# Transformer decoder layer with fp8-rounded attention and a ternary feed-forward block

A Trainium2 kernel in Tile, and a series of changes to it. Each change is traced through the code, then its result is given.

The kernel keeps sixteen row tiles `xt` of 128 by 512 F32 values in SBUF and passes them through three stages, each with its own pools. The first stage runs self-attention for each of the four batches, adds the residual and normalises the rows. The second stage takes the batches in pairs: `quantise_batch` builds one `qa` tile per batch, and `attend` runs for each of eight head groups, with the group's weights loaded once for both batches. The third stage turns the feed-forward weights into ternary BF16 tiles, quantises each row tile to integers, and runs the gated up and down products. The tensor engine does the products and transposes through PSUM, the vector, scalar and GpSimd engines do the arithmetic, and the dependencies between tile accesses and the slots of each tag order the work.

## The inputs

The reference program's inputs, by name, type and shape:

~~~text
x: float32 [4, 512, 512]
ctx_2048: float32 [4, 64, 512]
L0_attn_Wq: float32 [512, 512]
L0_attn_Wk: float32 [512, 512]
L0_attn_Wv: float32 [512, 512]
L0_attn_Wo: float32 [512, 512]
L0_xattn_ln_w: float32 [512]
L0_xattn_ln_b: float32 [512]
L0_xattn_wq: float32 [2048, 512]
L0_xattn_wq_scale: float32 []
L0_xattn_q_in_scale: float32 [512]
L0_xattn_wqx: float32 [2048, 512]
L0_xattn_wqx_scale: float32 []
L0_xattn_qx_in_scale: float32 [512]
L0_xattn_wk: float32 [1024, 512]
L0_xattn_wk_scale: float32 []
L0_xattn_k_in_scale: float32 [512]
L0_xattn_wv: float32 [1024, 512]
L0_xattn_wv_scale: float32 []
L0_xattn_v_in_scale: float32 [512]
L0_xattn_w_kv_x: float32 [2048, 512]
L0_xattn_qln_w: float32 [128]
L0_xattn_qln_b: float32 [128]
L0_xattn_kln_w: float32 [128]
L0_xattn_kln_b: float32 [128]
L0_xattn_qxln_w: float32 [128]
L0_xattn_qxln_b: float32 [128]
L0_xattn_kxln_w: float32 [128]
L0_xattn_kxln_b: float32 [128]
L0_xattn_wproj: float32 [512, 4096]
L0_xattn_proj_w_scale: float32 []
L0_xattn_proj_in_scale: float32 []
L0_xattn_proj_smooth: float32 [4096]
L0_ffn_w_gate_up: float32 [4096, 512]
L0_ffn_w_down: float32 [512, 2048]
~~~

## The kernel

This version passes the check below.

~~~python
import math
from contextlib import ExitStack
import concourse.bass as bass
import concourse.tile as tile
from concourse import mybir
from concourse._compat import with_exitstack
from concourse.masks import make_identity
F32 = mybir.dt.float32
BF16 = mybir.dt.bfloat16
U16 = mybir.dt.uint16
AF = mybir.ActivationFunctionType
ALU = mybir.AluOpType
AX = mybir.AxisListType
PSUM = bass.MemoryType.PSUM
P = 128
B, S, C = 4, 512, 512
SC = 64
NT = B * S // P
TPB = S // P
KC = C // P
G, HPG, D = 8, 2, 128
NH = G * HPG
F = 2048
FC = F // P
EPS = 1e-5
RND = 1.5 * 2.0**23
LN_W, LN_B = 0, 4
IN_SCALE = 8
SMOOTH = 24
QLN_W, QLN_B, QXLN_W, QXLN_B, KLN_W, KLN_B, KXLN_W, KXLN_B = range(56, 64)
NPAR = 64
WQ_S, WQX_S, WK_S, WV_S, PW_S, PIN_S = range(6)
Q0, QX0, K0, V0, NQKV = 0, 256, 512, 640, 768
@with_exitstack
def decoder_layer(
    ctx: ExitStack,
    tc: tile.TileContext,
    x: bass.AP,
    ctxT: bass.AP,
    wq1: bass.AP,
    wk1: bass.AP,
    wv1: bass.AP,
    wo1: bass.AP,
    wqkv: bass.AP,
    wkvx: bass.AP,
    wproj: bass.AP,
    wgu: bass.AP,
    wdn: bass.AP,
    par: bass.AP,
    scal: bass.AP,
    out: bass.AP,
):
    nc = tc.nc
    nc.scalar.preload_act_table_set("natural_log_exp_and_others")
    const = ctx.enter_context(tc.tile_pool(name="const", bufs=1))
    small = ctx.enter_context(tc.tile_pool(name="small", bufs=6))
    xres = ctx.enter_context(tc.tile_pool(name="xres", bufs=1))
    ident = const.tile([P, P], F32, name="ident")
    make_identity(nc, ident)
    eps_t = const.tile([P, 1], F32, name="eps_t")
    nc.gpsimd.memset(eps_t, EPS)
    xt = [xres.tile([P, C], F32, name=f"x{t}", tag=f"x{t}") for t in range(NT)]
    def newton_rstd(y, v):
        n = v.shape[1]
        t = small.tile([P, n], F32, name="rs_t", tag=f"rs_t{n}")
        nc.scalar.activation(y, v, AF.Ln)
        nc.scalar.activation(y, y, AF.Exp, scale=-0.5)
        nc.vector.tensor_tensor(t, y, y, ALU.mult)
        nc.vector.scalar_tensor_tensor(t, t, -0.5, v, ALU.mult, ALU.mult)
        nc.vector.scalar_tensor_tensor(y, t, 1.5, y, ALU.add, ALU.mult)
    def ln_stats(src, n, width):
        st = small.tile([P, n, 6], F32, name="ln_st", tag=f"ln_st{n}")
        mv = small.tile([P, n, 2], F32, name="ln_mv", tag=f"ln_mv{n}")
        for j in range(n):
            nc.vector.bn_stats(st[:, j, :], src[j])
            nc.vector.bn_aggr(mv[:, j, :], st[:, j, :])
        return mv
    def ln_rstd(mv, n):
        v = small.tile([P, n], F32, name="ln_v", tag=f"ln_v{n}")
        y = small.tile([P, n], F32, name="ln_y", tag=f"ln_y{n}")
        nc.vector.tensor_scalar(v, mv[:, :, 1], EPS, None, ALU.add)
        newton_rstd(y, v)
        return y
    def layernorm(tiles, dsts):
        n = len(tiles)
        mv = ln_stats(tiles, n, C)
        y = ln_rstd(mv, n)
        for j in range(n):
            nc.vector.tensor_scalar(
                dsts[j], tiles[j], mv[:, j, 0:1], y[:, j : j + 1], ALU.subtract, ALU.mult
            )
    def transpose4(dst, src, idn):
        for c in range(4):
            nc.tensor.transpose(dst[:, c, :], src[:, c * P : (c + 1) * P], idn)
    with tc.tile_pool(name="wA", bufs=1) as wA, tc.tile_pool(name="actA", bufs=2) as actA, tc.tile_pool(
        name="psA", bufs=6, space=PSUM
    ) as psA, tc.tile_pool(name="psAt", bufs=2, space=PSUM) as psAt:
        w1 = []
        for i in range(TPB):
            nc.sync.dma_start(xt[i], x[i * P : (i + 1) * P, :])
        for name, src in (("wq1", wq1), ("wk1", wk1), ("wv1", wv1), ("wo1", wo1)):
            w = wA.tile([P, KC, C], F32, name=name, tag=name)
            nc.sync.dma_start(w, src.rearrange("(c p) f -> p c f", p=P))
            w1.append(w)
        w_q, w_k, w_v, w_o = w1
        for t in range(TPB, NT):
            nc.sync.dma_start(xt[t], x[t * P : (t + 1) * P, :])
        par_t = const.tile([P, NPAR], F32, name="par_t")
        nc.sync.dma_start(par_t, par)
        scal_t = const.tile([P, 6], F32, name="scal_t")
        nc.sync.dma_start(scal_t, scal.broadcast_to([P, 6]))
        for b in range(B):
            xb = xt[b * TPB : (b + 1) * TPB]
            xT = actA.tile([P, KC, S], F32, name="xT")
            for i in range(TPB):
                pt = psAt.tile([P, 4, P], F32, name="ptA")
                transpose4(pt, xb[i], ident)
                nc.vector.tensor_copy(xT[:, :, i * P : (i + 1) * P], pt)
            q1 = actA.tile([P, TPB, C], F32, name="q1")
            k1 = actA.tile([P, TPB, C], F32, name="k1")
            for w, dst in ((w_q, q1), (w_k, k1)):
                for i in range(TPB):
                    ps = psA.tile([P, C], F32, name="psA_")
                    for c in range(KC):
                        nc.tensor.matmul(
                            ps, lhsT=xT[:, c, i * P : (i + 1) * P], rhs=w[:, c, :],
                            start=(c == 0), stop=(c == KC - 1),
                        )
                    nc.scalar.copy(dst[:, i, :], ps)
            vT = actA.tile([P, KC, S], F32, name="vT")
            for f in range(KC):
                ps = psA.tile([P, C], F32, name="psA_")
                for c in range(KC):
                    nc.tensor.matmul(
                        ps, lhsT=w_v[:, c, f * P : (f + 1) * P], rhs=xT[:, c, :],
                        start=(c == 0), stop=(c == KC - 1),
                    )
                nc.scalar.copy(vT[:, f, :], ps)
            a1 = actA.tile([P, KC, C], F32, name="a1")
            for e in range(KC):
                ps = psA.tile([P, C], F32, name="psA_")
                for i in range(TPB):
                    nc.tensor.matmul(
                        ps, lhsT=q1[:, i, e * P : (e + 1) * P], rhs=k1[:, i, :],
                        start=(i == 0), stop=(i == TPB - 1),
                    )
                nm = small.tile([P, 1], F32, name="nm")
                rs = small.tile([P, 1], F32, name="rsum")
                nc.vector.tensor_reduce(nm, ps, AX.X, ALU.max)
                nc.vector.tensor_scalar(nm, nm, -0.25, None, ALU.mult)
                nc.scalar.activation(a1[:, e, :], ps, AF.Exp, bias=nm, scale=0.25, accum_out=rs)
                nc.vector.reciprocal(rs, rs)
                nc.gpsimd.tensor_scalar(a1[:, e, :], a1[:, e, :], rs, 1.0, ALU.mult, ALU.mult)
            m1 = actA.tile([P, KC, C], F32, name="m1")
            for f in range(KC):
                ps = psA.tile([P, C], F32, name="psA_")
                for e in range(KC):
                    nc.tensor.matmul(
                        ps, lhsT=a1[:, e, f * P : (f + 1) * P], rhs=w_o[:, e, :],
                        start=(e == 0), stop=(e == KC - 1),
                    )
                nc.scalar.copy(m1[:, f, :], ps)
            for i in range(TPB):
                ps = psA.tile([P, C], F32, name="psA_")
                for f in range(KC):
                    nc.tensor.matmul(
                        ps, lhsT=vT[:, f, i * P : (i + 1) * P], rhs=m1[:, f, :],
                        start=(f == 0), stop=(f == KC - 1),
                    )
                nc.vector.tensor_tensor(xb[i], ps, xb[i], ALU.add)
            layernorm(xb, xb)
    inv_t = const.tile([P, SMOOTH + 2 * NH - IN_SCALE], F32, name="inv_t")
    nc.vector.reciprocal(inv_t, par_t[:, IN_SCALE : SMOOTH + 2 * NH])
    ws_t = const.tile([P, 5], F32, name="ws_t")
    for j, i in enumerate((WQ_S, WQ_S, WQX_S, WQX_S, WK_S)):
        nc.vector.tensor_copy(ws_t[:, j : j + 1], scal_t[:, i : i + 1])
    ws2_t = const.tile([P, 5], F32, name="ws2_t")
    nc.vector.tensor_tensor(ws2_t, ws_t, ws_t, ALU.mult)
    psc_t = const.tile([P, 1], F32, name="psc_t")
    nc.vector.tensor_tensor(
        psc_t, scal_t[:, PIN_S : PIN_S + 1], scal_t[:, PW_S : PW_S + 1], ALU.mult
    )
    sm_scale = 1.0 / math.sqrt(D)
    with ExitStack() as st:
        pool = lambda name, bufs, **kw: st.enter_context(tc.tile_pool(name=name, bufs=bufs, **kw))
        quants = pool("quants", 2)
        wts = pool("wts", 1)
        hat = pool("hat", 2)
        row = pool("row", 6)
        vals = pool("vals", 2)
        prob = pool("prob", 2)
        probT = pool("probT", 2)
        cross = pool("cross", 2)
        tmp = pool("tmp", 2)
        cat = pool("cat", 5)
        ps_mm = pool("ps_mm", 4, space=PSUM)
        ps_t = pool("ps_t", 2, space=PSUM)
        ps_s = pool("ps_s", 2, space=PSUM)
        def fp8_quant(dst, src, inv, mul=None):
            y = tmp.tile([P, S], BF16, name="fq_y")
            m = tmp.tile([P, S], BF16, name="fq_m")
            t = tmp.tile([P, S], F32, name="fq_t")
            nc.scalar.activation(y, src, AF.Copy, scale=inv)
            nc.vector.tensor_scalar(y, y, 448.0, -448.0, ALU.min, ALU.max)
            nc.vector.tensor_scalar(
                m.bitcast(U16), y.bitcast(U16), 0x7F80, None, ALU.bitwise_and
            )
            nc.vector.tensor_scalar(m, m, 2.0**-6, 1.5 * 2.0**20, ALU.max, ALU.mult)
            nc.vector.tensor_tensor(t, y, m, ALU.add)
            if mul is None:
                nc.vector.tensor_tensor(dst, t, m, ALU.subtract)
            else:
                nc.vector.tensor_tensor(t, t, m, ALU.subtract)
                nc.scalar.activation(dst, t, AF.Copy, scale=mul)
        def softmax_rows(p, ps):
            nm = small.tile([P, 1], F32, name="nm")
            rs = small.tile([P, 1], F32, name="rsum")
            nc.vector.tensor_reduce(nm, ps, AX.X, ALU.max)
            nc.vector.tensor_scalar(nm, nm, -sm_scale, None, ALU.mult)
            nc.scalar.activation(p, ps, AF.Exp, bias=nm, scale=sm_scale, accum_out=rs)
            nc.vector.reciprocal(rs, rs)
            nc.gpsimd.tensor_scalar(p, p, rs, 1.0, ALU.mult, ALU.mult)
        def quantise_batch(b):
            xb = xt[b * TPB : (b + 1) * TPB]
            xh = [row.tile([P, C], F32, name="xh", tag="row") for _ in range(TPB)]
            layernorm(xb, xh)
            qa = quants.tile([P, 4, KC, S], F32, name="qa")
            for c in range(KC):
                pt = ps_t.tile([P, 4, P], F32, name="pt")
                for i in range(TPB):
                    nc.tensor.transpose(pt[:, i, :], xh[i][:, c * P : (c + 1) * P], ident)
                ln = cat.tile([P, S], F32, name="lnT", tag="cat")
                nc.scalar.activation(
                    ln, pt.rearrange("p i s -> p (i s)"), AF.Identity,
                    scale=par_t[:, LN_W + c : LN_W + c + 1], bias=par_t[:, LN_B + c : LN_B + c + 1],
                )
                for w in range(4):
                    i = 4 * w + c
                    fp8_quant(
                        qa[:, w, c, :], ln, inv_t[:, i : i + 1],
                        par_t[:, IN_SCALE + i : IN_SCALE + i + 1],
                    )
            return qa
        def affine_T(dst, pt, w, b):
            nc.scalar.activation(
                dst, pt, AF.Identity, scale=par_t[:, w : w + 1], bias=par_t[:, b : b + 1]
            )
        def attend(b, bi, qa, cT, wg, wkv, wp, g):
            pk = ps_mm.tile([P, S], F32, name="pk", tag="mm")
            for c in range(KC):
                nc.tensor.matmul(
                    pk[:, : 2 * D], lhsT=cT[:, c, bi, :], rhs=wkv[:, c, :],
                    start=(c == 0), stop=(c == KC - 1),
                )
            mv = ln_stats([pk[:, :D]], 1, D)
            y = ln_rstd(mv, 1)
            kx = cross.tile([P, D], F32, name="kx")
            nc.vector.tensor_scalar(kx, pk[:, :D], mv[:, 0, 0:1], y, ALU.subtract, ALU.mult)
            vx = cross.tile([P, D], F32, name="vx")
            nc.scalar.copy(vx, pk[:, D : 2 * D])
            val = vals.tile([P, TPB, D], F32, name="val")
            qT = [row.tile([P, S], F32, name="qT", tag="row") for _ in range(5)]
            ptr = []
            xns = []
            for i in range(TPB):
                ts = slice(i * P, (i + 1) * P)
                pa = ps_mm.tile([P, S], F32, name="pa", tag="mm")
                pb = ps_mm.tile([P, S], F32, name="pb", tag="mm")
                for ps, w, at, n, src in (
                    (pa, 0, 0, 256, Q0), (pa, 1, 256, 256, QX0),
                    (pb, 2, 0, 128, K0), (pb, 3, 128, 128, V0),
                ):
                    for c in range(KC):
                        nc.tensor.matmul(
                            ps[:, at : at + n], lhsT=qa[:, w, c, ts], rhs=wg[c][:, src : src + n],
                            start=(c == 0), stop=(c == KC - 1),
                        )
                blocks = [pa[:, j * D : (j + 1) * D] for j in range(4)] + [pb[:, :D]]
                mv = ln_stats(blocks, 5, D)
                v = small.tile([P, 5], F32, name="qk_v")
                y = small.tile([P, 5], F32, name="qk_y")
                nc.vector.tensor_tensor(v, mv[:, :, 1], ws2_t, ALU.mult)
                nc.vector.tensor_scalar(v, v, EPS, None, ALU.add)
                newton_rstd(y, v)
                nc.vector.tensor_tensor(y, y, ws_t, ALU.mult)
                xn = hat.tile([P, 5, D], F32, name="xn")
                for j in range(5):
                    nc.vector.tensor_scalar(
                        xn[:, j, :], blocks[j], mv[:, j, 0:1], y[:, j : j + 1],
                        ALU.subtract, ALU.mult,
                    )
                nc.scalar.activation(
                    val[:, i, :], pb[:, D : 2 * D], AF.Copy, scale=scal_t[:, WV_S : WV_S + 1]
                )
                pt = ps_t.tile([P, 4, P], F32, name="pt")
                for j in range(4):
                    nc.tensor.transpose(pt[:, j, :], xn[:, j, :], ident)
                for j in range(4):
                    w, bb = ((QLN_W, QLN_B), (QXLN_W, QXLN_B))[j // 2]
                    affine_T(qT[j][:, ts], pt[:, j, :], w, bb)
                pt2 = ps_t.tile([P, 4, P], F32, name="pt2", tag="pt")
                nc.tensor.transpose(pt2[:, 0, :], xn[:, 4, :], ident)
                affine_T(qT[4][:, ts], pt2[:, 0, :], KLN_W, KLN_B)
            kT = qT[4]
            pt = ps_t.tile([P, 4, P], F32, name="pt")
            nc.tensor.transpose(pt[:, 0, :], kx, ident)
            kxT = cross.tile([P, P], F32, name="kxT")
            affine_T(kxT, pt[:, 0, :], KXLN_W, KXLN_B)
            cq = []
            def finish_head(po, col):
                q = cat.tile([P, S], F32, name="cq", tag="cat")
                fp8_quant(q, po, inv_t[:, SMOOTH - IN_SCALE + col : SMOOTH - IN_SCALE + col + 1])
                cq.append(q)
            for h in range(HPG):
                pT = probT.tile([P, TPB, S], F32, name="pT")
                for i in range(TPB):
                    ps = ps_s.tile([P, S], F32, name="ps")
                    nc.tensor.matmul(
                        ps, lhsT=qT[h][:, i * P : (i + 1) * P], rhs=kT, start=True, stop=True
                    )
                    p = prob.tile([P, S], F32, name="p")
                    softmax_rows(p, ps)
                    pt = ps_t.tile([P, 4, P], F32, name="pt")
                    transpose4(pt, p, ident)
                    nc.scalar.copy(pT[:, :, i * P : (i + 1) * P], pt)
                po = ps_mm.tile([P, S], F32, name="po", tag="mm")
                for c in range(TPB):
                    nc.tensor.matmul(
                        po, lhsT=val[:, c, :], rhs=pT[:, c, :], start=(c == 0), stop=(c == TPB - 1)
                    )
                finish_head(po, g * HPG + h)
            ps = ps_s.tile([P, TPB, HPG, SC], F32, name="psx", tag="ps")
            for i in range(TPB):
                for h in range(HPG):
                    nc.tensor.matmul(
                        ps[:, i, h, :], lhsT=qT[2 + h][:, i * P : (i + 1) * P], rhs=kxT[:, :SC],
                        start=True, stop=True,
                    )
            mx = small.tile([P, TPB * HPG], F32, name="mx")
            rs = small.tile([P, TPB * HPG], F32, name="rsx")
            p3 = prob.tile([P, TPB * HPG, SC], F32, name="p3", tag="p")
            ps3 = ps.rearrange("p i h t -> p (i h) t")
            nc.vector.tensor_reduce(mx, ps3, AX.X, ALU.max)
            nc.vector.tensor_tensor(
                p3, ps3, mx.unsqueeze(2).broadcast_to([P, TPB * HPG, SC]), ALU.subtract
            )
            nc.scalar.activation(p3, p3, AF.Exp, scale=sm_scale)
            nc.vector.tensor_reduce(rs, p3, AX.X, ALU.add)
            nc.vector.reciprocal(rs, rs)
            nc.vector.tensor_tensor(
                p3, p3, rs.unsqueeze(2).broadcast_to([P, TPB * HPG, SC]), ALU.mult
            )
            pt = ps_t.tile([P, 4, P], F32, name="pt")
            transpose4(pt, p3.rearrange("p a t -> p (a t)"), ident)
            pxT = cross.tile([P, S], F32, name="pxT", bufs=1)
            nc.vector.tensor_copy(pxT, pt.rearrange("p i s -> p (i s)"))
            for h in range(HPG):
                po = ps_mm.tile([P, S], F32, name="po", tag="mm")
                hs = slice(h * SC, (h + 1) * SC)
                nc.tensor.matmul(po, lhsT=vx[hs, :], rhs=pxT[hs, :], start=True, stop=True)
                finish_head(po, NH + g * HPG + h)
            for i in range(TPB):
                pp = ps_mm.tile([P, C], F32, name="pp", tag="mm")
                for j in range(4):
                    nc.tensor.matmul(
                        pp, lhsT=cq[j][:, i * P : (i + 1) * P], rhs=wp[:, j, :],
                        start=(j == 0), stop=(j == 3),
                    )
                xi = xt[b * TPB + i]
                nc.vector.scalar_tensor_tensor(xi, pp, psc_t, xi, ALU.mult, ALU.add)
        for pair in range(2):
            bs = (2 * pair, 2 * pair + 1)
            qas = [quantise_batch(b) for b in bs]
            cT = wts.tile([P, KC, 2, 2 * SC], F32, name="cT")
            nc.sync.dma_start(cT, ctxT[pair])
            for g in range(G):
                wg = []
                for c in range(KC):
                    w = wts.tile([P, NQKV], F32, name="wg", bufs=6)
                    nc.sync.dma_start(w, wqkv[g, :, c, :])
                    wg.append(w)
                wkv = wts.tile([P, KC, 2 * D], F32, name="wkv")
                nc.sync.dma_start(wkv, wkvx[g])
                wp = wts.tile([P, 4, C], F32, name="wp")
                nc.sync.dma_start(wp, wproj[g])
                for bi, b in enumerate(bs):
                    attend(b, bi, qas[bi], cT, wg, wkv, wp, g)
            for b in bs:
                xb = xt[b * TPB : (b + 1) * TPB]
                layernorm(xb, xb)
    with ExitStack() as st:
        pool = lambda name, bufs, **kw: st.enter_context(tc.tile_pool(name=name, bufs=bufs, **kw))
        wf = pool("wf", 1)
        wraw = pool("wraw", 8)
        act = pool("act", 2)
        ps_h = pool("ps_h", 4, space=PSUM)
        ps_f = pool("ps_f", 2, space=PSUM)
        ps_d = pool("ps_d", 2, space=PSUM)
        ident_h = wf.tile([P, P], BF16, name="ident_h")
        nc.vector.tensor_copy(ident_h, ident)
        ones = wf.tile([P, P], F32, name="ones")
        nc.vector.memset(ones, 1.0)
        def ternary(chunks, name, count):
            n = len(chunks)
            part = wf.tile([P, n], F32, name=f"{name}_part")
            raw = []
            for j, src in enumerate(chunks):
                r = wraw.tile([P, 2048], F32, name="raw")
                (nc.sync if j % 2 == 0 else nc.scalar).dma_start(r, src)
                nc.vector.tensor_reduce(
                    part[:, j : j + 1], r, AX.X, ALU.add, apply_absolute_value=True
                )
                raw.append(r)
            tot = wf.tile([P, 1], F32, name=f"{name}_tot")
            nc.vector.tensor_reduce(tot, part, AX.X, ALU.add)
            pm = ps_d.tile([P, C], F32, name="pm", tag="pd")
            nc.tensor.matmul(pm[:, 0:1], lhsT=ones, rhs=tot, start=True, stop=True)
            sc = wf.tile([P, 1], F32, name=f"{name}_sc")
            nc.vector.tensor_scalar(sc, pm[:, 0:1], 1.0 / count, EPS, ALU.mult, ALU.max)
            inv = wf.tile([P, 1], F32, name=f"{name}_inv")
            nc.vector.reciprocal(inv, sc)
            tern = []
            for j, r in enumerate(raw):
                t = wf.tile([P, 2048], BF16, name=f"{name}_t{j}")
                nc.vector.tensor_scalar(r, r, inv, 1.0, ALU.mult, ALU.min)
                nc.vector.tensor_scalar(r, r, -1.0, RND, ALU.max, ALU.add)
                nc.vector.tensor_scalar(t, r, RND, None, ALU.subtract)
                tern.append(t)
            return tern, sc
        gu, gu_s = ternary([wgu[j] for j in range(8)], "gu", 2 * F * C)
        dn, dn_s = ternary([wdn[j] for j in range(4)], "dn", F * C)
        def int8_rows(src, r, n, name, w_scale):
            mx = small.tile([P, 1], F32, name=f"{name}_mx")
            sc = small.tile([P, 1], F32, name=f"{name}_sc")
            ds = small.tile([P, 1], F32, name=f"{name}_ds")
            nc.vector.tensor_reduce(mx, src, AX.X, ALU.max, apply_absolute_value=True)
            nc.vector.tensor_scalar(mx, mx, EPS, None, ALU.max)
            nc.vector.reciprocal(sc, mx)
            nc.vector.tensor_scalar(sc, sc, 127.0, None, ALU.mult)
            nc.vector.reciprocal(ds, sc)
            nc.vector.tensor_tensor(ds, ds, w_scale, ALU.mult)
            xi = act.tile([P, n], BF16, name=f"{name}_i")
            nc.vector.tensor_scalar(r, src, sc, RND, ALU.mult, ALU.add)
            nc.vector.tensor_scalar(xi, r, RND, 127.0, ALU.subtract, ALU.min)
            return xi, ds
        for b in range(B):
            for t in range(b * TPB, (b + 1) * TPB):
                xi, ds = int8_rows(xt[t], act.tile([P, C], F32, name="xr"), C, "xi", gu_s)
                pt = ps_f.tile([P, 4, P], BF16, name="ptf")
                transpose4(pt, xi, ident_h)
                xiT = act.tile([P, KC, P], BF16, name="xiT")
                nc.scalar.copy(xiT, pt)
                h = act.tile([P, F], F32, name="h")
                for j in range(4):
                    pg = ps_h.tile([P, C], F32, name="pg", tag="ph")
                    pu = ps_h.tile([P, C], F32, name="pu", tag="ph")
                    for ps, w in ((pg, gu[2 * j]), (pu, gu[2 * j + 1])):
                        for c in range(KC):
                            nc.tensor.matmul(
                                ps, lhsT=xiT[:, c, :], rhs=w[:, c * C : (c + 1) * C],
                                start=(c == 0), stop=(c == KC - 1),
                            )
                    hj = h[:, j * C : (j + 1) * C]
                    nc.scalar.activation(hj, pg, AF.Silu, scale=ds)
                    nc.vector.scalar_tensor_tensor(hj, pu, ds, hj, ALU.mult, ALU.mult)
                hi, ds2 = int8_rows(h, h, F, "hi", dn_s)
                hiT = act.tile([P, FC, P], BF16, name="hiT")
                for j in range(4):
                    pt = ps_f.tile([P, 4, P], BF16, name="ptf")
                    transpose4(pt, hi[:, j * C : (j + 1) * C], ident_h)
                    nc.scalar.copy(hiT[:, 4 * j : 4 * j + 4, :], pt)
                pd = ps_d.tile([P, C], F32, name="pd", tag="pd")
                for f in range(FC):
                    nc.tensor.matmul(
                        pd, lhsT=hiT[:, f, :], rhs=dn[f // 4][:, (f % 4) * C : (f % 4 + 1) * C],
                        start=(f == 0), stop=(f == FC - 1),
                    )
                nc.vector.scalar_tensor_tensor(xt[t], pd, ds2, xt[t], ALU.mult, ALU.add)
            xb = xt[b * TPB : (b + 1) * TPB]
            layernorm(xb, xb)
            for i, t in enumerate(range(b * TPB, (b + 1) * TPB)):
                nc.sync.dma_start(out[t * P : (t + 1) * P, :], xb[i])
def _layout(i):
    import numpy as np
    def a(name):
        return np.asarray(i[name])
    def xa(name):
        return a("L0_xattn_" + name)
    def cols(v):
        return v.reshape(-1, P).T
    def heads(w, n):
        return w.reshape(G, n, KC, P).transpose(0, 3, 2, 1)
    cx = a("ctx_2048").reshape(2, 2, SC, KC, P).transpose(0, 4, 3, 1, 2)
    kvx = xa("w_kv_x").reshape(2, G * D, C)
    gu = a("L0_ffn_w_gate_up").reshape(2, 4, 512, KC, P).transpose(1, 0, 4, 3, 2)
    arrays = {
        "x": a("x").reshape(B * S, C),
        "ctxT": np.concatenate([cx, cx], axis=-1),
        "wq1": a("L0_attn_Wq"),
        "wk1": a("L0_attn_Wk"),
        "wv1": a("L0_attn_Wv"),
        "wo1": a("L0_attn_Wo"),
        "wqkv": np.concatenate(
            [heads(xa("wq"), HPG * D), heads(xa("wqx"), HPG * D), heads(xa("wk"), D), heads(xa("wv"), D)],
            axis=-1,
        ),
        "wkvx": np.concatenate([heads(kvx[0], D), heads(kvx[1], D)], axis=-1),
        "wproj": xa("wproj").reshape(C, 2, G, HPG, D).transpose(2, 4, 1, 3, 0).reshape(G, P, 4, C),
        "wgu": gu.reshape(8, P, KC * 512),
        "wdn": a("L0_ffn_w_down").reshape(C, 4, 4, P).transpose(1, 3, 2, 0).reshape(4, P, 4 * C),
        "par": np.concatenate(
            [
                cols(xa(n))
                for n in (
                    "ln_w", "ln_b", "q_in_scale", "qx_in_scale", "k_in_scale", "v_in_scale",
                    "proj_smooth", "qln_w", "qln_b", "qxln_w", "qxln_b", "kln_w", "kln_b",
                    "kxln_w", "kxln_b",
                )
            ],
            axis=1,
        ),
        "scal": np.stack(
            [
                xa(n).reshape(())
                for n in ("wq_scale", "wqx_scale", "wk_scale", "wv_scale", "proj_w_scale", "proj_in_scale")
            ]
        ).reshape(1, 6),
    }
    return {k: np.ascontiguousarray(v) for k, v in arrays.items()}
def kernel(**inputs):
    import concourse.bacc as _bacc
    from concourse.bass_utils import run_bass_kernel_spmd as _run
    nc = _bacc.Bacc("TRN2", target_bir_lowering=False, num_devices=1)
    arrays = {f"in_{k}_dram": v for k, v in _layout(inputs).items()}
    args = [
        nc.dram_tensor(name, v.shape, mybir.dt.from_np(v.dtype), kind="ExternalInput").ap()
        for name, v in arrays.items()
    ]
    args.append(nc.dram_tensor("out_0_dram", (B * S, C), F32, kind="ExternalOutput").ap())
    with tile.TileContext(nc) as tc:
        decoder_layer(tc, *args)
    r = _run(nc, [arrays], core_ids=[0])
    return r.results[0]["out_0_dram"].reshape(B, S, C)
~~~

## The check

Each version is built for the chip and then run in the instruction-level simulator with its race detector on. The run must end, and the outputs must be finite and agree with the reference within bounds. A version can fail by a data race (a PSUM bank conflict among them), a semaphore race, a deadlock, NaN or inf, wrong values, a read of memory that it has not written, or a refusal by the build. The simulator fills memory that was never written with NaN and refuses most reads of bytes that still belong to an earlier tile. Tile gives a tile its slot at its first write; tiles of one tag take their slots in the order in which the code first writes them, while other ready work may be reordered; a deadlock over slots is found when the kernel is built.

## Change 1, to the kernel above

~~~diff
--- before.py
+++ after.py
@@ -368,9 +368,9 @@
                     )
                 xi = xt[b * TPB + i]
                 nc.vector.scalar_tensor_tensor(xi, pp, psc_t, xi, ALU.mult, ALU.add)
+        qas = {b: quantise_batch(b) for b in range(2)}
         for pair in range(2):
             bs = (2 * pair, 2 * pair + 1)
-            qas = [quantise_batch(b) for b in bs]
             cT = wts.tile([P, KC, 2, 2 * SC], F32, name="cT")
             nc.sync.dma_start(cT, ctxT[pair])
             for g in range(G):
@@ -384,7 +384,9 @@
                 wp = wts.tile([P, 4, C], F32, name="wp")
                 nc.sync.dma_start(wp, wproj[g])
                 for bi, b in enumerate(bs):
-                    attend(b, bi, qas[bi], cT, wg, wkv, wp, g)
+                    attend(b, bi, qas[b], cT, wg, wkv, wp, g)
+                    if g == G - 1 and b + 2 < B:
+                        qas[b + 2] = quantise_batch(b + 2)
             for b in bs:
                 xb = xt[b * TPB : (b + 1) * TPB]
                 layernorm(xb, xb)
@@ -400,6 +402,8 @@
         nc.vector.tensor_copy(ident_h, ident)
         ones = wf.tile([P, P], F32, name="ones")
         nc.vector.memset(ones, 1.0)
+        nrnd = wf.tile([P, 1], F32, name="nrnd")
+        nc.vector.memset(nrnd, -RND)
         def ternary(chunks, name, count):
             n = len(chunks)
             part = wf.tile([P, n], F32, name=f"{name}_part")
@@ -407,9 +411,13 @@
             for j, src in enumerate(chunks):
                 r = wraw.tile([P, 2048], F32, name="raw")
                 (nc.sync if j % 2 == 0 else nc.scalar).dma_start(r, src)
-                nc.vector.tensor_reduce(
-                    part[:, j : j + 1], r, AX.X, ALU.add, apply_absolute_value=True
-                )
+                if j % 2 == 0:
+                    nc.vector.tensor_reduce(
+                        part[:, j : j + 1], r, AX.X, ALU.add, apply_absolute_value=True
+                    )
+                else:
+                    mag = act.tile([P, 2048], F32, name="mag", tag="h")
+                    nc.scalar.activation(mag, r, AF.Abs, accum_out=part[:, j : j + 1])
                 raw.append(r)
             tot = wf.tile([P, 1], F32, name=f"{name}_tot")
             nc.vector.tensor_reduce(tot, part, AX.X, ALU.add)
@@ -424,7 +432,7 @@
                 t = wf.tile([P, 2048], BF16, name=f"{name}_t{j}")
                 nc.vector.tensor_scalar(r, r, inv, 1.0, ALU.mult, ALU.min)
                 nc.vector.tensor_scalar(r, r, -1.0, RND, ALU.max, ALU.add)
-                nc.vector.tensor_scalar(t, r, RND, None, ALU.subtract)
+                nc.scalar.activation(t, r, AF.Identity, bias=nrnd)
                 tern.append(t)
             return tern, sc
         gu, gu_s = ternary([wgu[j] for j in range(8)], "gu", 2 * F * C)
~~~

The change quantises batches 0 and 1 before the pair loop, quantises each batch `b + 2` right after `attend` finishes batch `b`, and moves part of the `ternary` work to the scalar engine. Two things are to be checked: whether each new `qa` takes a `quants` slot whose last reader is already issued, and whether `mag` can share tag `h` in `act` with the later `h` tiles.

`quants` has 2 buffers, and `qa` is its only tag. In the pass `g` = 7 of pair 0 the code order is `attend` of batch 0, `quantise_batch(2)`, `attend` of batch 1, `quantise_batch(3)`. The third `qa` takes the slot of batch 0, whose last reader is the `attend` just before it; the fourth takes that of batch 1, likewise. The rows they read are `xt[8]` to `xt[15]`, while pair 0 writes only `xt[0]` to `xt[7]`. `qas[b]` names the matching batch in both pairs.

`mag` and `h` are both 2048 F32 values, 8 KiB, so tag `h` keeps its size and its 2 slots. Each of the six `mag` tiles has one access, its `AF.Abs` write, so its slot returns without waiting on later code, and all six precede the first `h`. Each sum lands in its own odd column of `part`. `r` holds `RND` plus -1, 0 or 1, so adding `nrnd` is exact. The Trainium skill, page "ScalarE: Activation LUTs", puts identity and abs in every table set.

Verdict: it passes the check.

Result: the version passed the check.

## Change 2, on top of change 1

~~~diff
--- before.py
+++ after.py
@@ -451,43 +451,49 @@
             nc.vector.tensor_scalar(r, src, sc, RND, ALU.mult, ALU.add)
             nc.vector.tensor_scalar(xi, r, RND, 127.0, ALU.subtract, ALU.min)
             return xi, ds
-        for b in range(B):
-            for t in range(b * TPB, (b + 1) * TPB):
-                xi, ds = int8_rows(xt[t], act.tile([P, C], F32, name="xr"), C, "xi", gu_s)
+        def ffn_up(t):
+            xi, ds = int8_rows(xt[t], act.tile([P, C], F32, name="xr"), C, "xi", gu_s)
+            pt = ps_f.tile([P, 4, P], BF16, name="ptf")
+            transpose4(pt, xi, ident_h)
+            xiT = act.tile([P, KC, P], BF16, name="xiT")
+            nc.scalar.copy(xiT, pt)
+            h = act.tile([P, F], F32, name="h")
+            for j in range(4):
+                pg = ps_h.tile([P, C], F32, name="pg", tag="ph")
+                pu = ps_h.tile([P, C], F32, name="pu", tag="ph")
+                for ps, w in ((pg, gu[2 * j]), (pu, gu[2 * j + 1])):
+                    for c in range(KC):
+                        nc.tensor.matmul(
+                            ps, lhsT=xiT[:, c, :], rhs=w[:, c * C : (c + 1) * C],
+                            start=(c == 0), stop=(c == KC - 1),
+                        )
+                hj = h[:, j * C : (j + 1) * C]
+                nc.scalar.activation(hj, pg, AF.Silu, scale=ds)
+                nc.vector.scalar_tensor_tensor(hj, pu, ds, hj, ALU.mult, ALU.mult)
+            return int8_rows(h, h, F, "hi", dn_s)
+        def ffn_down(t, hi, ds):
+            hiT = act.tile([P, FC, P], BF16, name="hiT")
+            for j in range(4):
                 pt = ps_f.tile([P, 4, P], BF16, name="ptf")
-                transpose4(pt, xi, ident_h)
-                xiT = act.tile([P, KC, P], BF16, name="xiT")
-                nc.scalar.copy(xiT, pt)
-                h = act.tile([P, F], F32, name="h")
-                for j in range(4):
-                    pg = ps_h.tile([P, C], F32, name="pg", tag="ph")
-                    pu = ps_h.tile([P, C], F32, name="pu", tag="ph")
-                    for ps, w in ((pg, gu[2 * j]), (pu, gu[2 * j + 1])):
-                        for c in range(KC):
-                            nc.tensor.matmul(
-                                ps, lhsT=xiT[:, c, :], rhs=w[:, c * C : (c + 1) * C],
-                                start=(c == 0), stop=(c == KC - 1),
-                            )
-                    hj = h[:, j * C : (j + 1) * C]
-                    nc.scalar.activation(hj, pg, AF.Silu, scale=ds)
-                    nc.vector.scalar_tensor_tensor(hj, pu, ds, hj, ALU.mult, ALU.mult)
-                hi, ds2 = int8_rows(h, h, F, "hi", dn_s)
-                hiT = act.tile([P, FC, P], BF16, name="hiT")
-                for j in range(4):
-                    pt = ps_f.tile([P, 4, P], BF16, name="ptf")
-                    transpose4(pt, hi[:, j * C : (j + 1) * C], ident_h)
-                    nc.scalar.copy(hiT[:, 4 * j : 4 * j + 4, :], pt)
-                pd = ps_d.tile([P, C], F32, name="pd", tag="pd")
-                for f in range(FC):
-                    nc.tensor.matmul(
-                        pd, lhsT=hiT[:, f, :], rhs=dn[f // 4][:, (f % 4) * C : (f % 4 + 1) * C],
-                        start=(f == 0), stop=(f == FC - 1),
-                    )
-                nc.vector.scalar_tensor_tensor(xt[t], pd, ds2, xt[t], ALU.mult, ALU.add)
-            xb = xt[b * TPB : (b + 1) * TPB]
-            layernorm(xb, xb)
-            for i, t in enumerate(range(b * TPB, (b + 1) * TPB)):
-                nc.sync.dma_start(out[t * P : (t + 1) * P, :], xb[i])
+                transpose4(pt, hi[:, j * C : (j + 1) * C], ident_h)
+                nc.scalar.copy(hiT[:, 4 * j : 4 * j + 4, :], pt)
+            pd = ps_d.tile([P, C], F32, name="pd", tag="pd")
+            for f in range(FC):
+                nc.tensor.matmul(
+                    pd, lhsT=hiT[:, f, :], rhs=dn[f // 4][:, (f % 4) * C : (f % 4 + 1) * C],
+                    start=(f == 0), stop=(f == FC - 1),
+                )
+            nc.vector.scalar_tensor_tensor(xt[t], pd, ds, xt[t], ALU.mult, ALU.add)
+            if t % TPB == TPB - 1:
+                ts = range(t - TPB + 1, t + 1)
+                layernorm([xt[i] for i in ts], [xt[i] for i in ts])
+                for i in ts:
+                    nc.sync.dma_start(out[i * P : (i + 1) * P, :], xt[i])
+        ready = ffn_up(0)
+        for t in range(NT):
+            following = ffn_up(t + 1) if t + 1 < NT else None
+            ffn_down(t, *ready)
+            ready = following
 def _layout(i):
     import numpy as np
     def a(name):
~~~

The change splits the feed-forward loop into `ffn_up` and `ffn_down`, and issues `ffn_up(t + 1)` ahead of `ffn_down(t)`. Two things are to be checked: whether the `hi` and `ds` tiles of row `t` keep their slots until `ffn_down(t)` has read them, and whether the slots of `act`, `ps_f` and `ps_h` can be granted in the new order of first writes.

`hi` is the tile `hi_i` of `act`, with 2 slots, and `ds` is `hi_ds` of `small`, with 6. `ffn_up(t + 1)` writes its own `hi_i` and `hi_ds` while row t's are still unread. `ffn_down(t, *ready)` comes next and holds the readers of row t's pair: 16 transposes of `hi` and the closing `scalar_tensor_tensor`. Row t + 2 is first written in the next trip, behind those readers. Two of each are live, against 2 and 6 slots.

The new order of `ptf` is one in `ffn_up(t + 1)`, then four in `ffn_down(t)`. Each is read by the `nc.scalar.copy` that follows its transposes, so with 2 slots a request waits only on earlier code. `ph`, with 4 slots, serves `ffn_up` alone, and every `pg` and `pu` is consumed in its own `j`. `xr`, `xi_i`, `xiT` and `h` end inside `ffn_up`, and `hiT` inside `ffn_down`. `ffn_up(t + 1)` reads `xt[t + 1]`, which `ffn_down(t)` does not touch; the `layernorm` covers four rows whose `ffn_up` and residual adds precede it.

Verdict: it passes the check.

Result: the version passed the check.

## Change 3, to the kernel above

~~~diff
--- before.py
+++ after.py
@@ -368,9 +368,9 @@
                     )
                 xi = xt[b * TPB + i]
                 nc.vector.scalar_tensor_tensor(xi, pp, psc_t, xi, ALU.mult, ALU.add)
+        qas = {b: quantise_batch(b) for b in range(2)}
         for pair in range(2):
             bs = (2 * pair, 2 * pair + 1)
-            qas = [quantise_batch(b) for b in bs]
             cT = wts.tile([P, KC, 2, 2 * SC], F32, name="cT")
             nc.sync.dma_start(cT, ctxT[pair])
             for g in range(G):
~~~

The change moves the calls of `quantise_batch` ahead of the pair loop, where they run for batches 0 and 1 and fill a dictionary `qas`. Two things are to be checked: whether `qas[bi]` holds the quantised rows of batch `b` in every pass of the pair loop, and whether both `qa` tiles keep their `quants` slots until their last `attend` has read them.

`qas` is filled once, by `range(2)`, with keys 0 and 1, and `quantise_batch` is called for no other batch. The call in the loop is `attend(b, bi, qas[bi], cT, wg, wkv, wp, g)`, where `bi` counts 0 and 1 inside each pair. In pair 0, `bs` is (0, 1), so `bi` equals `b` and the tiles match. In pair 1, `bs` is (2, 3) while `bi` is again 0 and 1, so batch 2 reads the rows of batch 0 and batch 3 those of batch 1.

Inside `attend`, `qa` is the source of all four products with `wg`, for all eight groups. The context `cT` comes from `ctxT[pair]`, and the residual goes to `xt[b * TPB + i]`. Pair 1 therefore adds attention computed from another batch's rows to its own rows, in all eight tiles of batches 2 and 3.

The slots hold. `quants` has 2 buffers, only two `qa` tiles are ever written, and both stay until pair 1 has read them. No access is out of order; half of the output carries wrong values.

Verdict: it gives wrong values.

Result: the version gave wrong values.

~~~text
output 0 (4, 512, 512): relative error 8.335e-02 (under 2e-2 is asked for); farthest at (3, 352, 84): 2.6565983295440674 for 3.2989180088043213
~~~

## Change 4, to the kernel above

~~~diff
--- before.py
+++ after.py
@@ -391,7 +391,7 @@
     with ExitStack() as st:
         pool = lambda name, bufs, **kw: st.enter_context(tc.tile_pool(name=name, bufs=bufs, **kw))
         wf = pool("wf", 1)
-        wraw = pool("wraw", 8)
+        wraw = pool("wraw", 1)
         act = pool("act", 2)
         ps_h = pool("ps_h", 4, space=PSUM)
         ps_f = pool("ps_f", 2, space=PSUM)
~~~

The change lowers the buffer count of the `wraw` pool, which holds the raw weight chunks in `ternary`, from 8 to 1. Two things are to be checked: whether each `raw` tile can get a slot when its load is issued, given the readers of earlier chunks that come later in the code, and whether the rounding loop reads every chunk's own weights.

With one buffer, tag `raw` has one slot. `ternary` appends every `r` to `raw`, and the rounding loop after the statistics reads and rewrites them all. So chunk 0 of `gu` takes the slot at its load and keeps it until the rounding loop's `nc.vector.tensor_scalar(t, r, RND, None, ALU.subtract)` has read it.

That step waits on a chain. The rounding of chunk 0 needs `inv`; `inv` needs `sc`; `sc` needs the matmul into `pm`; the matmul needs `tot`; and `tot` reduces all eight columns of `part`. Column 1 is written by the `tensor_reduce` of chunk 1, which needs the `dma_start` of chunk 1. That load is the first write of the second `raw` tile and needs the only slot. The slot is held by chunk 0, whose release needs the rounding: one slot, two tiles wanted, and the circle is closed.

The rounding loop would not read another chunk's weights, because no load may overwrite a tile whose readers are outstanding. The loop is never reached, and the feed-forward rows behind it have no `gu` weights.

Verdict: it deadlocks.

Result: the version deadlocked.

~~~text
DeadlockException: Deadlock detected!
Tile raw_18418 (needed by I-18419, InstDMACopy from kernel.py::409) is waiting for a slot of tag 'raw' (without tag= or offset=, a tile's tag is its name) of pool 'wraw' (bufs=1); all of that tag's slots are held by raw_18415.
Tile xi_i_18898 (needed by I-18900, InstTensorScalarPtr from kernel.py::444) is waiting for a slot of tag 'xi_i' (without tag= or offset=, a tile's tag is its name) of pool 'act' (bufs=2); all of that tag's slots are held by xi_i_18650, xi_i_18774.
Tile xr_19163 (needed by I-19174, InstTensorScalarPtr from kernel.py::443) is waiting for a slot of tag 'xr' (without tag= or offset=, a tile's tag is its name) of pool 'act' (bufs=2); all of that tag's slots are held by xr_18888, xr_19039.
[cut]
~~~

## Change 5, to the kernel above

~~~diff
--- before.py
+++ after.py
@@ -405,7 +405,7 @@
             part = wf.tile([P, n], F32, name=f"{name}_part")
             raw = []
             for j, src in enumerate(chunks):
-                r = wraw.tile([P, 2048], F32, name="raw")
+                r = wraw.tile([P, 2048], F32, name=f"{name}_raw{j}")
                 (nc.sync if j % 2 == 0 else nc.scalar).dma_start(r, src)
                 nc.vector.tensor_reduce(
                     part[:, j : j + 1], r, AX.X, ALU.add, apply_absolute_value=True
~~~

The change gives every raw weight chunk in `ternary` its own tile name, and so its own tag, in the `wraw` pool. Two things are to be checked: whether the `wraw` pool with its twelve tags at 8 buffers each fits in SBUF beside `wf`, `act` and `xres`, and whether each tile in `raw` still holds its chunk when the rounding loop reads it.

A tile without `tag=` uses its name as its tag. The name is now `f"{name}_raw{j}"`, and `ternary` is called with 8 chunks under `gu` and 4 under `dn`. `wraw` therefore has twelve tags, `gu_raw0` to `gu_raw7` and `dn_raw0` to `dn_raw3`. The pool is opened with `pool("wraw", 8)`, and that count applies to each tag. One tile is 2048 F32 values, 8 KiB per partition, so the pool asks for 12 × 8 × 8 = 768 KiB.

The Trainium skill, page "SBUF — State Buffer", gives 224 KiB active per partition, about 208 KiB of it usable. `wraw` alone exceeds that more than three times, before `xres` with 32 KiB and the 48 KiB of ternary tiles in `wf` are counted.

The contents of the tiles are no problem. Each tag is used by a single tile, so no later load could take the slot of a chunk that the rounding loop has yet to read, and seven of its eight slots would stay empty. The pool cannot be placed, so the build stops there.

Verdict: the build refuses it.

Result: the version was refused by the build.

~~~text
ValueError: Not enough space for pool "wraw" with 768 kb per partition, max_allocated=0 in MemoryType.SB. There was 119.9375 kb per partition left
  Pool allocated at kernel.py:392
  line 541, in kernel: decoder_layer(tc, *args)
~~~

## Change 6, on top of change 2

~~~diff
--- before.py
+++ after.py
@@ -368,9 +368,9 @@
                     )
                 xi = xt[b * TPB + i]
                 nc.vector.scalar_tensor_tensor(xi, pp, psc_t, xi, ALU.mult, ALU.add)
-        qas = {b: quantise_batch(b) for b in range(2)}
         for pair in range(2):
             bs = (2 * pair, 2 * pair + 1)
+            qas = [quantise_batch(b) for b in bs]
             cT = wts.tile([P, KC, 2, 2 * SC], F32, name="cT")
             nc.sync.dma_start(cT, ctxT[pair])
             for g in range(G):
@@ -384,9 +384,7 @@
                 wp = wts.tile([P, 4, C], F32, name="wp")
                 nc.sync.dma_start(wp, wproj[g])
                 for bi, b in enumerate(bs):
-                    attend(b, bi, qas[b], cT, wg, wkv, wp, g)
-                    if g == G - 1 and b + 2 < B:
-                        qas[b + 2] = quantise_batch(b + 2)
+                    attend(b, bi, qas[bi], cT, wg, wkv, wp, g)
             for b in bs:
                 xb = xt[b * TPB : (b + 1) * TPB]
                 layernorm(xb, xb)
@@ -402,8 +400,6 @@
         nc.vector.tensor_copy(ident_h, ident)
         ones = wf.tile([P, P], F32, name="ones")
         nc.vector.memset(ones, 1.0)
-        nrnd = wf.tile([P, 1], F32, name="nrnd")
-        nc.vector.memset(nrnd, -RND)
         def ternary(chunks, name, count):
             n = len(chunks)
             part = wf.tile([P, n], F32, name=f"{name}_part")
@@ -411,13 +407,9 @@
             for j, src in enumerate(chunks):
                 r = wraw.tile([P, 2048], F32, name="raw")
                 (nc.sync if j % 2 == 0 else nc.scalar).dma_start(r, src)
-                if j % 2 == 0:
-                    nc.vector.tensor_reduce(
-                        part[:, j : j + 1], r, AX.X, ALU.add, apply_absolute_value=True
-                    )
-                else:
-                    mag = act.tile([P, 2048], F32, name="mag", tag="h")
-                    nc.scalar.activation(mag, r, AF.Abs, accum_out=part[:, j : j + 1])
+                nc.vector.tensor_reduce(
+                    part[:, j : j + 1], r, AX.X, ALU.add, apply_absolute_value=True
+                )
                 raw.append(r)
             tot = wf.tile([P, 1], F32, name=f"{name}_tot")
             nc.vector.tensor_reduce(tot, part, AX.X, ALU.add)
@@ -432,7 +424,7 @@
                 t = wf.tile([P, 2048], BF16, name=f"{name}_t{j}")
                 nc.vector.tensor_scalar(r, r, inv, 1.0, ALU.mult, ALU.min)
                 nc.vector.tensor_scalar(r, r, -1.0, RND, ALU.max, ALU.add)
-                nc.scalar.activation(t, r, AF.Identity, bias=nrnd)
+                nc.vector.tensor_scalar(t, r, RND, None, ALU.subtract)
                 tern.append(t)
             return tern, sc
         gu, gu_s = ternary([wgu[j] for j in range(8)], "gu", 2 * F * C)
~~~

The change returns quantisation to the top of the pair loop and the `ternary` work to the vector engine, while `ffn_up` and `ffn_down` stay split. Two things are to be checked: whether the second pair's `qa` tiles get `quants` slots whose readers have all been issued, and whether `hi` and `ds` of row `t` survive `ffn_up(t + 1)` until `ffn_down(t)` reads them.

`quants` has 2 buffers for the tag `qa`. The list `qas = [quantise_batch(b) for b in bs]` is rebuilt at the top of each pass, so in pair 1 `qas[0]` is batch 2 and `qas[1]` is batch 3, the order in which `enumerate(bs)` gives `bi`. Their two `qa` tiles take the slots of batches 0 and 1. The last readers of those slots are the two `attend` calls with `g` = 7 in pair 0, which stand earlier in the code. The rows read, `xt[8]` to `xt[15]`, are untouched by pair 0.

`hi` lives in tag `hi_i` of `act`, with 2 slots, and `ds` in `hi_ds` of `small`, with 6. `ffn_up(t + 1)` fills one more of each; then `ffn_down(t, *ready)` reads row t's, and only the next trip writes row t + 2. Two are live at once.

In `ternary`, `nrnd` and `mag` go together with every use. Each column of `part` gets one `tensor_reduce`, and the eight `raw` slots hold all eight `gu` chunks until they are rounded.

Verdict: it passes the check.

Result: the version passed the check.
